# Hardware loops on the sync, scalar, tensor and GpSimd queues replaced by loops unrolled at build time, across all stages of the GNN kernel

A Trainium2 kernel in raw Bass, reviewed for correctness before it was run.

## The reference

~~~python
import numpy as np
import jax
import jax.numpy as jnp
def _softmax(x, axis=-1):
    return jax.nn.softmax(x, axis=axis)
def _gelu(x):
    return jax.nn.gelu(x, approximate=True)
def _silu(x):
    return jax.nn.silu(x)
def _sigmoid(x):
    return jax.nn.sigmoid(x)
def _layernorm(x, axis=-1, eps=1e-05):
    m = jnp.mean(x, axis=axis, keepdims=True)
    v = jnp.var(x, axis=axis, keepdims=True)
    return (x - m) / jnp.sqrt(v + eps)
def _scatter_add(tgt, idx, src, axis=0):
    return tgt.at[idx].add(src)
def _segment_sum(src, seg, n):
    return jax.ops.segment_sum(src, seg, n)
kernel_name = 'mk_gnn_preln_d4_gnn_r8_034a32'
def setup_inputs(seed: int=0):
    np.random.seed(seed)
    _w = jnp.asarray
    def _rec_inputs():
        import jax
        import jax.numpy as jnp
        _gk = jax.random.key(seed)
        x = -0.0003713 + 1 * jax.random.normal(jax.random.fold_in(_gk, 1), (6250, 128), jnp.float32)
        src = jax.random.randint(jax.random.fold_in(_gk, 2), (100000,), 0, 6250, jnp.int32)
        dst = jax.random.randint(jax.random.fold_in(_gk, 3), (100000,), 0, 6250, jnp.int32)
        _o = jnp.argsort(dst, stable=True)
        src = src[_o]
        dst = dst[_o]
        edge_attr_64 = 0.000167468 + 1.0002 * jax.random.normal(jax.random.fold_in(_gk, 11), (100000, 64), jnp.float32)
        edge_weight = jax.random.uniform(jax.random.fold_in(_gk, 13), (100000,), jnp.float32, 0.0, 8)
        edge_weight1 = jax.random.uniform(jax.random.fold_in(_gk, 14), (100000, 1), jnp.float32, 0.0, 1)
        return (x, src, dst, edge_attr_64, edge_weight, edge_weight1)
    x, src, dst, edge_attr_64, edge_weight, edge_weight1 = _rec_inputs()
    def _L0_gnn_setup():
        import jax, jax.numpy as jnp
        import numpy as np
        N_NODES = 12500
        N_EDGES = 200000
        HIDDEN = 128
        N_FILTERS = 64
        CUTOFF = 8.0
        BN_EPS = 0.001
        key = jax.random.key(seed)
        ks = jax.random.split(key, 12)
        x = jax.random.normal(ks[0], (N_NODES, HIDDEN), dtype=jnp.float32)
        edge_index = jax.random.randint(ks[1], (2, N_EDGES), 0, N_NODES, dtype=jnp.int32)
        edge_weight = jax.random.uniform(ks[2], (N_EDGES,), dtype=jnp.float32) * CUTOFF
        edge_attr = jax.random.uniform(ks[3], (N_EDGES, 1), dtype=jnp.float32)
        s = 0.05
        Wf1 = jax.random.normal(ks[4], (1, N_FILTERS), dtype=jnp.float32) * s
        bf1 = jnp.zeros((N_FILTERS,), jnp.float32)
        Wf2 = jax.random.normal(ks[5], (N_FILTERS, N_FILTERS), dtype=jnp.float32) * s
        bf2 = jnp.zeros((N_FILTERS,), jnp.float32)
        Wi1 = jax.random.normal(ks[6], (HIDDEN, HIDDEN), dtype=jnp.float32) * s
        bi1 = jnp.zeros((HIDDEN,), jnp.float32)
        Wi2 = jax.random.normal(ks[7], (HIDDEN, HIDDEN), dtype=jnp.float32) * s
        bi2 = jnp.zeros((HIDDEN,), jnp.float32)
        gamma = jnp.ones((HIDDEN,), jnp.float32)
        beta = jnp.zeros((HIDDEN,), jnp.float32)
        mov_mean = jax.random.normal(ks[8], (HIDDEN,), dtype=jnp.float32) * 0.01
        mov_var = jnp.ones((HIDDEN,), jnp.float32)
        return {'x': x, 'edge_index': edge_index, 'edge_weight': edge_weight, 'edge_attr': edge_attr, 'Wf1': Wf1, 'bf1': bf1, 'Wf2': Wf2, 'bf2': bf2, 'Wi1': Wi1, 'bi1': bi1, 'Wi2': Wi2, 'bi2': bi2, 'gamma': gamma, 'beta': beta, 'mov_mean': mov_mean, 'mov_var': mov_var}
    _L0_gnn_all = _L0_gnn_setup()
    _L0_gnn_in = {k: v for k, v in _L0_gnn_all.items() if k in ('Wf1', 'bf1', 'Wf2', 'bf2', 'Wi1', 'bi1', 'Wi2', 'bi2', 'gamma', 'beta', 'mov_mean', 'mov_var')}
    del _L0_gnn_all
    def _L1_gnn_setup():
        import jax, jax.numpy as jnp
        import numpy as np
        N, E, D, L = (6250, 100000, 128, 2)
        NEG_SLOPE = 0.2
        LN_EPS = 1e-05
        key = jax.random.key(seed)
        ks = jax.random.split(key, 6)
        scale = 1.0 / np.sqrt(D)
        x = jax.random.normal(ks[0], (N, D), dtype=jnp.float32)
        edge_index = jax.random.randint(ks[1], (2, E), 0, N, dtype=jnp.int64)
        W = jax.random.normal(ks[2], (L, D, D), dtype=jnp.float32) * scale
        att_src = jax.random.normal(ks[3], (L, D), dtype=jnp.float32) * scale
        att_dst = jax.random.normal(ks[4], (L, D), dtype=jnp.float32) * scale
        bias = jnp.zeros((L, D), dtype=jnp.float32)
        gamma = jnp.ones((L, D), dtype=jnp.float32)
        beta = jnp.zeros((L, D), dtype=jnp.float32)
        return {'x': x, 'edge_index': edge_index, 'W': W, 'att_src': att_src, 'att_dst': att_dst, 'bias': bias, 'gamma': gamma, 'beta': beta}
    _L1_gnn_all = _L1_gnn_setup()
    _L1_gnn_in = {k: v for k, v in _L1_gnn_all.items() if k in ('W', 'att_src', 'att_dst', 'bias', 'gamma', 'beta')}
    del _L1_gnn_all
    def _L2_gnn_setup():
        import jax, jax.numpy as jnp
        import numpy as np
        N_NODES = 12500
        N_EDGES = 80000
        HID = 128
        EDGE_D = 64
        GLOB_D = 64
        LN_EPS = 1e-05
        def _linear(x, W, b):
            return x @ W.T + b
        key = jax.random.key(seed)
        ks = jax.random.split(key, 16)
        s = lambda d: 1.0 / np.sqrt(d)
        inp = {'node_state': jax.random.normal(ks[0], (N_NODES, HID), jnp.float32), 'edge_index': jax.random.randint(ks[1], (2, N_EDGES), 0, N_NODES, jnp.int64), 'edge_state': jax.random.normal(ks[2], (N_EDGES, EDGE_D), jnp.float32), 'global_state': jax.random.normal(ks[3], (GLOB_D,), jnp.float32), 'Wm1': jax.random.uniform(ks[4], (HID, HID + EDGE_D + GLOB_D), jnp.float32, -s(HID + EDGE_D + GLOB_D), s(HID + EDGE_D + GLOB_D)), 'bm1': jnp.zeros((HID,), jnp.float32), 'Wm2': jax.random.uniform(ks[5], (HID, HID), jnp.float32, -s(HID), s(HID)), 'bm2': jnp.zeros((HID,), jnp.float32), 'Wu1': jax.random.uniform(ks[6], (HID, HID + HID + GLOB_D), jnp.float32, -s(HID + HID + GLOB_D), s(HID + HID + GLOB_D)), 'bu1': jnp.zeros((HID,), jnp.float32), 'Wu2': jax.random.uniform(ks[7], (HID, HID), jnp.float32, -s(HID), s(HID)), 'bu2': jnp.zeros((HID,), jnp.float32), 'ln_g': jnp.ones((HID,), jnp.float32), 'ln_b': jnp.zeros((HID,), jnp.float32)}
        return inp
    _L2_gnn_all = _L2_gnn_setup()
    _L2_gnn_in = {k: v for k, v in _L2_gnn_all.items() if k in ('global_state', 'Wm1', 'bm1', 'Wm2', 'bm2', 'Wu1', 'bu1', 'Wu2', 'bu2', 'ln_g', 'ln_b')}
    del _L2_gnn_all
    def _L3_gnn_setup():
        import jax, jax.numpy as jnp
        import numpy as np
        N = 12500
        E = 400000
        IN = 128
        H = 8
        C = 16
        NEG_SLOPE = 0.2
        key = jax.random.key(seed)
        k1, k2, k3, k4, k5, k6 = jax.random.split(key, 6)
        x = jax.random.normal(k1, (N, IN), dtype=jnp.float32)
        edge_index = jax.random.randint(k2, (2, E), 0, N, dtype=jnp.int32)
        W = jax.random.normal(k3, (IN, H * C), dtype=jnp.float32) / np.float32(np.sqrt(IN))
        att_src = jax.random.normal(k4, (H, C), dtype=jnp.float32) / np.float32(np.sqrt(C))
        att_dst = jax.random.normal(k5, (H, C), dtype=jnp.float32) / np.float32(np.sqrt(C))
        bias = jax.random.normal(k6, (H * C,), dtype=jnp.float32) * 0.01
        return {'x': x, 'edge_index': edge_index, 'W': W, 'att_src': att_src, 'att_dst': att_dst, 'bias': bias}
    _L3_gnn_all = _L3_gnn_setup()
    _L3_gnn_in = {k: v for k, v in _L3_gnn_all.items() if k in ('W', 'att_src', 'att_dst', 'bias')}
    del _L3_gnn_all
    return {'x': x, 'src': src, 'dst': dst, 'edge_attr_64': edge_attr_64, 'edge_weight': edge_weight, 'edge_weight1': edge_weight1, 'L0_gnn_Wf1': _L0_gnn_in['Wf1'], 'L0_gnn_bf1': _L0_gnn_in['bf1'], 'L0_gnn_Wf2': _L0_gnn_in['Wf2'], 'L0_gnn_bf2': _L0_gnn_in['bf2'], 'L0_gnn_Wi1': _L0_gnn_in['Wi1'], 'L0_gnn_bi1': _L0_gnn_in['bi1'], 'L0_gnn_Wi2': _L0_gnn_in['Wi2'], 'L0_gnn_bi2': _L0_gnn_in['bi2'], 'L0_gnn_gamma': _L0_gnn_in['gamma'], 'L0_gnn_beta': _L0_gnn_in['beta'], 'L0_gnn_mov_mean': _L0_gnn_in['mov_mean'], 'L0_gnn_mov_var': _L0_gnn_in['mov_var'], 'L1_gnn_W': _L1_gnn_in['W'], 'L1_gnn_att_src': _L1_gnn_in['att_src'], 'L1_gnn_att_dst': _L1_gnn_in['att_dst'], 'L1_gnn_bias': _L1_gnn_in['bias'], 'L1_gnn_gamma': _L1_gnn_in['gamma'], 'L1_gnn_beta': _L1_gnn_in['beta'], 'L2_gnn_global_state': _L2_gnn_in['global_state'], 'L2_gnn_Wm1': _L2_gnn_in['Wm1'], 'L2_gnn_bm1': _L2_gnn_in['bm1'], 'L2_gnn_Wm2': _L2_gnn_in['Wm2'], 'L2_gnn_bm2': _L2_gnn_in['bm2'], 'L2_gnn_Wu1': _L2_gnn_in['Wu1'], 'L2_gnn_bu1': _L2_gnn_in['bu1'], 'L2_gnn_Wu2': _L2_gnn_in['Wu2'], 'L2_gnn_bu2': _L2_gnn_in['bu2'], 'L2_gnn_ln_g': _L2_gnn_in['ln_g'], 'L2_gnn_ln_b': _L2_gnn_in['ln_b'], 'L3_gnn_W': _L3_gnn_in['W'], 'L3_gnn_att_src': _L3_gnn_in['att_src'], 'L3_gnn_att_dst': _L3_gnn_in['att_dst'], 'L3_gnn_bias': _L3_gnn_in['bias']}
def reference(x, src, dst, edge_attr_64, edge_weight, edge_weight1, L0_gnn_Wf1, L0_gnn_bf1, L0_gnn_Wf2, L0_gnn_bf2, L0_gnn_Wi1, L0_gnn_bi1, L0_gnn_Wi2, L0_gnn_bi2, L0_gnn_gamma, L0_gnn_beta, L0_gnn_mov_mean, L0_gnn_mov_var, L1_gnn_W, L1_gnn_att_src, L1_gnn_att_dst, L1_gnn_bias, L1_gnn_gamma, L1_gnn_beta, L2_gnn_global_state, L2_gnn_Wm1, L2_gnn_bm1, L2_gnn_Wm2, L2_gnn_bm2, L2_gnn_Wu1, L2_gnn_bu1, L2_gnn_Wu2, L2_gnn_bu2, L2_gnn_ln_g, L2_gnn_ln_b, L3_gnn_W, L3_gnn_att_src, L3_gnn_att_dst, L3_gnn_bias):
    import jax
    import jax.numpy as jnp
    def _L0_gnn_ref(x, edge_index, edge_weight, edge_attr, Wf1, bf1, Wf2, bf2, Wi1, bi1, Wi2, bi2, gamma, beta, mov_mean, mov_var):
        import jax, jax.numpy as jnp
        import numpy as np
        N_NODES = 12500
        N_EDGES = 200000
        HIDDEN = 128
        N_FILTERS = 64
        CUTOFF = 8.0
        BN_EPS = 0.001
        row, col = (edge_index[0], edge_index[1])
        scaled = edge_weight * (2.0 / CUTOFF) - 1.0
        h = jnp.tanh(scaled[:, None] @ Wf1 + bf1)
        filters = h @ Wf2 + bf2
        cut = 0.5 * (jnp.cos(edge_weight * jnp.pi / CUTOFF) + 1.0)
        cut = jnp.where(edge_weight <= CUTOFF, cut, 0.0)
        filters = filters * cut[:, None]
        fsum = jnp.sum(filters, axis=-1, keepdims=True)
        messages = x[col] * fsum
        agg = jax.ops.segment_sum(messages, row, num_segments=x.shape[0])
        out = jax.nn.softplus(agg @ Wi1 + bi1) @ Wi2 + bi2
        out = gamma * (out - mov_mean) * jax.lax.rsqrt(mov_var + BN_EPS) + beta
        return out
    def _L1_gnn_ref(x, edge_index, W, att_src, att_dst, bias, gamma, beta):
        import jax, jax.numpy as jnp
        import numpy as np
        N, E, D, L = (6250, 100000, 128, 2)
        NEG_SLOPE = 0.2
        LN_EPS = 1e-05
        n = x.shape[0]
        loops = jnp.arange(n, dtype=edge_index.dtype)
        ei = jnp.concatenate([edge_index, jnp.stack([loops, loops])], axis=1)
        src, dst = (ei[0], ei[1])
        for l in range(W.shape[0]):
            h = x @ W[l]
            a_src = h @ att_src[l]
            a_dst = h @ att_dst[l]
            logit = jax.nn.leaky_relu(a_src[src] + a_dst[dst], NEG_SLOPE)
            m = jax.ops.segment_max(logit, dst, num_segments=n)
            e = jnp.exp(logit - m[dst])
            s = jax.ops.segment_sum(e, dst, num_segments=n)
            alpha = e / s[dst]
            msg = h[src] * alpha[:, None]
            x_att = jax.ops.segment_sum(msg, dst, num_segments=n) + bias[l]
            y = x + x_att
            mu = jnp.mean(y, axis=-1, keepdims=True)
            var = jnp.var(y, axis=-1, keepdims=True)
            x = (y - mu) * jax.lax.rsqrt(var + LN_EPS) * gamma[l] + beta[l]
        return x
    def _L2_gnn_ref(node_state, edge_index, edge_state, global_state, Wm1, bm1, Wm2, bm2, Wu1, bu1, Wu2, bu2, ln_g, ln_b):
        import jax, jax.numpy as jnp
        import numpy as np
        N_NODES = 12500
        N_EDGES = 80000
        HID = 128
        EDGE_D = 64
        GLOB_D = 64
        LN_EPS = 1e-05
        def _linear(x, W, b):
            return x @ W.T + b
        src, dst = (edge_index[0], edge_index[1])
        num_nodes = node_state.shape[0]
        num_edges = edge_state.shape[0]
        g_edges = jnp.broadcast_to(global_state[None, :], (num_edges, GLOB_D))
        msg_in = jnp.concatenate([node_state[src], edge_state, g_edges], axis=-1)
        messages = _linear(jax.nn.relu(_linear(msg_in, Wm1, bm1)), Wm2, bm2)
        aggregated = jax.ops.segment_sum(messages, dst, num_segments=num_nodes)
        degree = jax.ops.segment_sum(jnp.ones((num_edges,), node_state.dtype), dst, num_segments=num_nodes)
        aggregated = aggregated / jnp.maximum(degree, 1.0)[:, None]
        g_nodes = jnp.broadcast_to(global_state[None, :], (num_nodes, GLOB_D))
        upd_in = jnp.concatenate([node_state, aggregated, g_nodes], axis=-1)
        delta = _linear(jax.nn.relu(_linear(upd_in, Wu1, bu1)), Wu2, bu2)
        h = node_state + delta
        mu = jnp.mean(h, axis=-1, keepdims=True)
        var = jnp.mean(jnp.square(h - mu), axis=-1, keepdims=True)
        return (h - mu) * jax.lax.rsqrt(var + LN_EPS) * ln_g + ln_b
    def _L3_gnn_ref(x, edge_index, W, att_src, att_dst, bias):
        import jax, jax.numpy as jnp
        import numpy as np
        N = 12500
        E = 400000
        IN = 128
        H = 8
        C = 16
        NEG_SLOPE = 0.2
        n = x.shape[0]
        h = (x @ W).reshape(n, H, C)
        loop = jnp.arange(n, dtype=edge_index.dtype)
        src = jnp.concatenate([edge_index[0], loop])
        dst = jnp.concatenate([edge_index[1], loop])
        a_src = jnp.einsum('nhc,hc->nh', h, att_src)
        a_dst = jnp.einsum('nhc,hc->nh', h, att_dst)
        alpha = jax.nn.leaky_relu(a_src[src] + a_dst[dst], NEG_SLOPE)
        amax = jax.lax.stop_gradient(jax.ops.segment_max(alpha, dst, num_segments=n))
        ex = jnp.exp(alpha - amax[dst])
        denom = jax.ops.segment_sum(ex, dst, num_segments=n)
        w = ex / (denom[dst] + 1e-16)
        msg = h[src] * w[:, :, None]
        out = jax.ops.segment_sum(msg, dst, num_segments=n)
        return out.reshape(n, H * C) + bias
    edge_index = jnp.stack([src, dst])
    h = jnp.maximum(_layernorm(x, axis=-1), 0.0)
    x = x + _L0_gnn_ref(h, edge_index, edge_weight, edge_weight1, L0_gnn_Wf1, L0_gnn_bf1, L0_gnn_Wf2, L0_gnn_bf2, L0_gnn_Wi1, L0_gnn_bi1, L0_gnn_Wi2, L0_gnn_bi2, L0_gnn_gamma, L0_gnn_beta, L0_gnn_mov_mean, L0_gnn_mov_var)
    h = jnp.maximum(_layernorm(x, axis=-1), 0.0)
    x = x + _L1_gnn_ref(h, edge_index, L1_gnn_W, L1_gnn_att_src, L1_gnn_att_dst, L1_gnn_bias, L1_gnn_gamma, L1_gnn_beta)
    h = jnp.maximum(_layernorm(x, axis=-1), 0.0)
    x = x + _L2_gnn_ref(h, edge_index, edge_attr_64, L2_gnn_global_state, L2_gnn_Wm1, L2_gnn_bm1, L2_gnn_Wm2, L2_gnn_bm2, L2_gnn_Wu1, L2_gnn_bu1, L2_gnn_Wu2, L2_gnn_bu2, L2_gnn_ln_g, L2_gnn_ln_b)
    h = jnp.maximum(_layernorm(x, axis=-1), 0.0)
    x = x + _L3_gnn_ref(h, edge_index, L3_gnn_W, L3_gnn_att_src, L3_gnn_att_dst, L3_gnn_bias)
    return x
_drawn_inputs = setup_inputs
def setup_inputs(seed=0):
    import zlib
    import numpy as np
    out = dict(_drawn_inputs(seed))
    spreads = {'L0_gnn_bf1': (0.0, 0.1),
     'L0_gnn_bf2': (0.0, 0.1),
     'L0_gnn_bi1': (0.0, 0.1),
     'L0_gnn_bi2': (0.0, 0.1),
     'L0_gnn_gamma': (1.0, 0.2),
     'L0_gnn_beta': (0.0, 0.1),
     'L0_gnn_mov_var': (1.0, 0.2),
     'L1_gnn_bias': (0.0, 0.1),
     'L1_gnn_gamma': (1.0, 0.2),
     'L1_gnn_beta': (0.0, 0.1),
     'L2_gnn_bm1': (0.0, 2.0),
     'L2_gnn_bm2': (0.0, 2.0),
     'L2_gnn_bu1': (0.0, 1.118),
     'L2_gnn_bu2': (0.0, 0.374),
     'L2_gnn_ln_g': (1.0, 0.2),
     'L2_gnn_ln_b': (0.0, 0.1)}
    factors = {'edge_attr_64': 8.0,
     'L0_gnn_Wf1': 3.082,
     'L0_gnn_mov_mean': 6.001,
     'L1_gnn_att_dst': 20.063,
     'L2_gnn_Wm1': 5.091,
     'L2_gnn_Wm2': 4.212,
     'L3_gnn_att_dst': 131.228,
     'L3_gnn_bias': 8.0}
    for name, (base, spread) in spreads.items():
        noise = np.random.default_rng([zlib.crc32(name.encode()), seed]).standard_normal(out[name].shape)
        drawn = base * np.exp(spread * noise) if base else spread * noise
        out[name] = jnp.asarray(drawn.astype(out[name].dtype))
    for name, factor in factors.items():
        out[name] = (out[name] * factor).astype(out[name].dtype)
    return out
~~~

## The kernel before

This version passed the check below.

Parts that the change does not touch are left out, as marked.

~~~python
from contextlib import ExitStack, contextmanager
import concourse.bass as bass
from concourse import mybir
F32 = mybir.dt.float32
I32 = mybir.dt.int32
BF16 = mybir.dt.bfloat16
ALU = mybir.AluOpType
ACT = mybir.ActivationFunctionType
AX = mybir.AxisListType
P = 128
N = 6250
E = 100000
D = 128
EA = 64
NF = 64
NODE_TILES = -(-N // P)
NB2 = NODE_TILES + NODE_TILES % 2
GN = 4
NG = -(-NODE_TILES // GN)
NBP = GN * NG
FULL = N // P
REST = N - FULL * P
EP, EC = 128, 784
WHOLE = E // EP
SPILL = E - EP * WHOLE
G = 8
MAX_TILES = (E + NODE_TILES * (P - 1)) // P
NT = -(-MAX_TILES // (2 * G)) * 2 * G
ITERS = NT // (2 * G)
SLOTS = NT * P
MAX_PAIRS = (E + NODE_TILES * (2 * P - 1)) // (2 * P)
NTS = -(-MAX_PAIRS // (4 * G)) * 8 * G
SLOTS_S = NTS * P
NTP = NT + G
DEEP = 4
ROUNDS = ITERS * 2 // DEEP
SC = 14
CHUNKS = 7
NO_NODE = 63 * P
CH = EC // CHUNKS
CR = CH // (2 * SC)
RW = 72
R_DLOC, R_SRC, R_POS, R_W, R_SLOC = 64, 65, 66, 67, 68
AW = D + 8
MW = 132
SKIP = 1 << 20
LN_EPS = 1e-5
BN_EPS = 1e-3
CUTOFF = 8.0
SLOPE = 0.2
PI = 3.141592653589793
class Steps:
    def __init__(self, eng, sem, start=0):
        self.eng, self.sem, self.start, self.n = eng, sem, start, 0
    def then(self, ins):
        ins.then_inc(self.sem, 1)
        self.n += 1
        self.eng.wait_ge(self.sem, self.start + self.n)
def later(i):
    return not (isinstance(i, int) and i == 0)
def looped(eng, n, body):
    body(0, True)
    with eng.Fori(1, n) as i:
        body(i, False)
def written_out(n, body):
    for i in range(n):
        body(i, i == 0)
def gnn(nc, a, out):
    ctx = ExitStack()
    names = [0]
    def sem(name):
        names[0] += 1
        return nc.alloc_semaphore(name=f"{name}_{names[0]}")
    @contextmanager
    def stage_of_work():
        before = nc.snapshot_sems()
        yield
        nc.clear_and_free_semaphores(nc.allocated_since(before))
        nc.all_engine_barrier()
    def dram(name, shape, dt=F32):
        return nc.dram_tensor(name, shape, dt, kind="Internal").ap()
    def sbuf(stack, name, shape, dt=F32):
        names[0] += 1
        return stack.enter_context(nc.sbuf_tensor(f"{name}_{names[0]}", shape, dt))
# ... lines 85 to 89 left out
    with ctx:
        def sb(name, shape, dt=F32):
            return sbuf(ctx, name, shape, dt)
        bank = [ctx.enter_context(nc.psum_tensor(f"bank{i}", [P, 512], F32)) for i in range(8)]
# ... lines 94 to 101 left out
        X = sb("X", [P, NBP, D])
        ACC = sb("ACC", [P, NBP, AW])
        H = sb("H", [P, NBP, AW])
        XI = sb("XI", [P, NBP, D])
        Y = sb("Y", [P, NBP, D])
# ... lines 107 to 159 left out
        def relu(v, then, t):
            then(v.tensor_scalar(t, t, 0.0, None, ALU.max))
        def setup():
            arenas = [[t[:, :, :].rearrange("p b f -> p (b f)"), 0] for t in (Y, XI, H)]
# ... lines 164 to 183 left out
            arenas.append(acc_arena)
            wf2 = tb([P, NF, NF])
            node = [tb([EP, EC], I32) for q in range(2)]
            keys, slots = tb([EP, 2, EC], BF16), tb([EP, 2, EC])
# ... lines 188 to 207 left out
            acc_i = [acc_of_d, acc_of_s]
            wf1, bf1 = tb([P, NF]), tb([P, NF])
            fscale, fbias = tb([P, NF]), tb([P, NF])
            bf2, wf2_sum, bf2_sum = tb([P, NF]), tb([P, NF]), tb([P, 1])
            wm1, wm2, wu1, wu2 = tb([P, 256]), tb([P, D]), tb([P, 320]), tb([P, D])
            half_pi = tb([P, 1])
# ... lines 214 to 219 left out
            with stage_of_work():
# ... lines 221 to 244 left out
                NW = len(vec) + len(mat) + 7 + 9 + len(bias_row)
                with nc.Block() as block:
                    @block.sync
                    def _(sp):
# ... lines 249 to 254 left out
                        sp.dma_start(wt[0:SPILL, WHOLE:WHOLE + 1], spilled(a["edge_weight"])).then_inc(edges_in, 16)
                        sp.dma_start(wf1, a["L0_gnn_Wf1"].to_broadcast([P, NF])).then_inc(edges_in, 16)
                        sp.dma_start(bf1, a["L0_gnn_bf1"].unsqueeze(0).to_broadcast([P, NF])).then_inc(edges_in, 16)
                        sp.dma_start(bf2, a["L0_gnn_bf2"].unsqueeze(0).to_broadcast([P, NF])).then_inc(edges_in, 16)
                        sp.dma_start(wf2, a["L0_gnn_Wf2"].unsqueeze(0).to_broadcast([P, NF, NF])).then_inc(edges_in, 16)
                        for t, v in vec.values():
                            sp.dma_start(t[:, :], v.unsqueeze(0).to_broadcast([P, D])).then_inc(weights_in, 16)
# ... lines 262 to 281 left out
                        msg_v = msg_d.rearrange("(k p j) w -> p k (j w)", p=P, j=G)
                        scatter_rounds = EC // (2 * SC)
                        part = -(-(NTS // G) // scatter_rounds)
                        assert part * scatter_rounds == NTS // G
                        def pad_messages(k, n):
                            sp.dma_start(msg_v[:, bass.ds(k, n), :],
                                         pad_msg.unsqueeze(1).to_broadcast([P, n, G * MW])).then_inc(msgs_padded, 16)
                        def body(i, first):
                            if not first:
                                pad_messages(i * part, part)
                            for h in range(2):
                                if not first:
                                    sp.wait_ge(scattered[h], i * (16 * SC))
                                if h and isinstance(i, int) and i:
                                    at = WHOLE - (EC - SC)
                                    sp.dma_start(rec[h][:, 0:at, 0:EA], attr_v[:, EC - SC:WHOLE, :]).then_inc(attr_in[h], 16)
                                    sp.dma_start(rec[h][0:SPILL, at, 0:EA],
                                                 a["edge_attr_64"][EP * WHOLE:E]).then_inc(attr_in[h], 16)
                                else:
                                    sp.dma_start(rec[h][:, :, 0:EA],
                                                 attr_v[:, bass.ds((2 * i + h) * SC, SC), :]).then_inc(attr_in[h], 16)
                        body(0, True)
                        pad_messages(0, part)
                        with sp.Fori(1, scatter_rounds - 1) as i:
                            body(i, False)
                        body(scatter_rounds - 1, False)
                        sp.wait_ge(msgs_padded, 16 * scatter_rounds)
                    @block.gpsimd
                    def _(pool):
                        st = Steps(pool, steps_p)
                        st.then(pool.memset(ident[:, :], 0.0))
                        st.then(pool.affine_select(out=ident[:, :], in_=ident[:, :], compare_op=ALU.not_equal, fill=1.0,
                                                   base=0, pattern=[[-1, P]], channel_multiplier=1))
                        st.then(pool.tensor_copy(ident_b[:, :], ident[:, :]))
                        st.then(pool.memset(tri[:, :], 1.0))
                        st.then(pool.affine_select(out=tri[:, :], in_=tri[:, :], compare_op=ALU.is_gt, fill=0.0,
                                                   base=0, pattern=[[1, P]], channel_multiplier=-1))
                        st.then(pool.memset(ones[:, :], 1.0))
                        st.then(pool.memset(src_ix[:, NT:NT + DEEP * G], 0))
                        st.then(pool.iota(iota_row[:, :], [[1, P]], base=0, channel_multiplier=0,
                                          allow_small_or_imprecise_dtypes=True))
                        st.then(pool.iota(iota_t[:, :], [[1, NTP]], base=0, channel_multiplier=0,
                                          allow_small_or_imprecise_dtypes=True))
                        st.then(pool.memset(zero1[:, :], 0.0))
                        for t in bias_row:
# ... lines 327 to 335 left out
                        st.then(pool.iota(pr[:, :, R_SRC:R_SRC + 1], [[1, G], [1, 1]], base=0, channel_multiplier=G,
                                          allow_small_or_imprecise_dtypes=True))
                        st.then(pool.memset(pm[:, :, D:D + 1], -1.0))
                        pool.sem_inc(pads, 1)
# ... lines 340 to 348 left out
                        def body(i, first):
                            for h in range(2):
# ... lines 351 to 354 left out
                                    pool.wait_ge(slots_s, i * 2 + h)
                                nc.gpsimd.tensor_tensor(pos[1][:, 0:CH], pos[1][:, 0:CH], cums[h][:, 1, :], ALU.add) \
                                    .then_inc(slots_s, 1)
                        looped(pool, NB2 // 2, body)
                        pool.wait_ge(filled, 16)
                        def scatter(i, h, dmas, columns):
                            pool.wait_ge(attr_in[h], i * 16 + 16 * dmas)
                            pool.sem_inc(tick, 1)
                            pool.wait_ge(meta_in[h], i * 2 + 2)
                            pool.sem_inc(tick, 1)
                            for j in range(columns):
                                pool.indirect_dma_start(rec_d, bass.IndirectOffsetOnAxis(ap=ixs[h][:, j:j + 1], axis=0),
                                                        rec[h][:, j, :], None, bounds_check=SLOTS - 1, oob_is_err=False) \
                                    .then_inc(scattered[h], 16)
                        last, unused = EC // (2 * SC) - 1, EC - WHOLE - 1
                        with pool.Fori(0, last) as i:
                            for h in range(2):
                                scatter(i, h, 1, SC)
                        scatter(last, 0, 1, SC)
                        scatter(last, 1, 2, SC - unused)
                        for h in range(2):
                            pool.wait_ge(scattered[h], 16 * (SC * (last + 1) - (unused if h else 0)))
                    @block.tensor
                    def _(pe):
                        pe.wait_ge(consts, 1)
                        def body(i, first, last=False):
                            for h in range(2):
                                pe.wait_ge(tanh_ready[h], i * 2 + 2)
                                for q in range(2):
                                    ins = nc.tensor.matmul(bank[6 + q][0:EP, 0:EC // 2], diag[h][0:EP, 0:EP],
                                                           th[h][:, q * (EC // 2):(q + 1) * (EC // 2)],
                                                           start=first and h == 0, stop=last and h == 1)
                                ins.then_inc(tanh_used[h], 1)
                        pe.wait_ge(counts_ready, 1)
                        for q in range(2):
                            nc.tensor.matmul(bank[q][:, 0:NB2], tri[0:EP, :], count[q], start=True, stop=True)
                            nc.tensor.matmul(bank[2 + q][:, 0:NB2], ones[0:EP, :], count[q], start=True,
                                             stop=True).then_inc(offs_in_psum, 1)
                        body(0, True)
                        with pe.Fori(1, NF // 2 - 1) as i:
                            body(i, False)
                        body(NF // 2 - 1, False, True)
                        pe.wait_ge(weights_in, 16 * NW)
                        for n, (w, lo, hi) in enumerate(((wm1, 0, 128), (wm1, 128, 192), (wm1, 192, 256), (wm2, 0, 128))):
                            nc.tensor.transpose(bank[4][0:hi - lo, n * P:n * P + P], w[:, lo:hi], ident[:, :]).then_inc(wT_ready, 1)
                        for n, (w, lo, hi) in enumerate(((wu1, 0, 128), (wu1, 128, 256), (wu1, 256, 320), (wu2, 0, 128))):
                            nc.tensor.transpose(bank[5][0:hi - lo, n * P:n * P + P], w[:, lo:hi], ident[:, :]).then_inc(wT_ready, 1)
                        pe.wait_ge(wT_copied, 1)
                        for l in range(3):
                            nc.tensor.transpose(bank[4][:, l * P:l * P + P], wx[l][:, 0:D], ident[:, :]).then_inc(wT_ready, 1)
                        pe.wait_ge(wT_copied, 2)
                        pe.wait_ge(att_ready, 1)
                        for l in range(3):
                            nc.tensor.matmul(bank[5][:, 16 * l:16 * l + 2 * heads_of[l]], wT[l], att[l], start=True,
                                             stop=True).then_inc(wT_ready, 1)
                        pe.wait_ge(filter_taken, 1)
                        pe.wait_ge(wT_copied, 1)
                        nc.tensor.matmul(bank[6][:, 0:P], gs_b, wmcT[:, :], start=True, stop=True)
                        nc.tensor.matmul(bank[7][:, 0:1], wucT[:, :], gs_col[:, :], start=True, stop=True).then_inc(cvec_ready, 1)
                        pe.wait_ge(upto_ready, 1)
                        for q in range(2):
                            nc.tensor.transpose(bank[q][0:NB2, 0:P], upto[q], ident[:, :]).then_inc(upto_turned, 1)
                        for q in range(2):
                            pe.wait_ge(reached_ready, q + 1)
                            for n in range(2):
                                nc.tensor.matmul(bank[2 + n][0:1, 0:NTP // 2], ones[0:NODE_TILES, 0:1],
                                                 reached[0:NODE_TILES, n * (NTP // 2):(n + 1) * (NTP // 2)],
                                                 start=True, stop=True).then_inc(tiles_counted, 1)
                    @block.scalar
                    def _(act):
                        st = Steps(act, steps_a)
                        act.wait_ge(src_keys, 1)
                        def sign_round(i, first):
                            for h in range(2):
# ... lines 429 to 431 left out
                                nc.scalar.activation(equal[2 * h + 1], key[1], ACT.Sign, scale=-1.0,
                                                     bias=sign_at[:, bass.ds(b, 1)],
                                                     accum_out=signs[:, bass.ds(b + 1, 1)]).then_inc(sign_sums, 1)
                        looped(act, NB2 // 2, sign_round)
                        act.wait_ge(filt_ready, 1)
                        def body(i, first):
                            for h in range(2):
# ... lines 439 to 443 left out
                                nc.scalar.activation(th[h], wt, ACT.Tanh, bias=fbias[0:EP, bass.ds(f, 1)],
                                                     scale=fscale[0:EP, bass.ds(f, 1)]).then_inc(tanh_ready[h], 1)
                        looped(act, NF // 2, body)
                        st.then(nc.scalar.activation(cosine, cosine, ACT.Sin, bias=half_pi[0:EP, :], scale=-PI / CUTOFF))
                        act.sem_inc(cos_ready, 1)
# ... lines 449 to 456 left out
                        for l in range(3):
                            st.then(nc.scalar.copy(wT[l], bank[4][:, l * P:l * P + P]))
                        act.sem_inc(wT_copied, 1)
                        def rounds(lo, hi):
                            def body(i, first):
                                for h in range(2):
                                    if first:
                                        act.wait_ge(cleared, 2)
                                    else:
                                        act.wait_ge(scattered[h], i * (16 * SC))
                                    nc.scalar.copy(rec[h][:, :, EA:EA + 5], meta[:, bass.ds((2 * i + h) * SC, SC), :]) \
                                        .then_inc(meta_in[h], 1)
                                    nc.scalar.copy(ixs[h], row[0][:, bass.ds((2 * i + h) * SC, SC)]).then_inc(meta_in[h], 1)
                            if lo == 0:
                                body(0, True)
                            with act.Fori(max(lo, 1), hi) as i:
                                body(i, False)
                        for c in range(CHUNKS - 1):
                            act.wait_ge(chunk_ready, c + 1)
                            rounds(c * CR, (c + 1) * CR)
                        act.wait_ge(wT_ready, 14)
                        for l in range(3):
                            st.then(nc.scalar.copy(wx[l][:, D:D + 2 * heads_of[l]], bank[5][:, 16 * l:16 * l + 2 * heads_of[l]]))
                        act.wait_ge(bnv, 1)
                        st.then(nc.scalar.activation(bn_scale[:, :], bn_scale[:, :], ACT.Sqrt, bias=zero1[:, :]))
                        act.sem_inc(bns, 1)
                        act.wait_ge(chunk_ready, CHUNKS)
                        rounds((CHUNKS - 1) * CR, CHUNKS * CR - 2)
                        act.wait_ge(root_asked, 1)
                        nc.scalar.activation(var[:, :], var[:, :], ACT.Sqrt, bias=zero1[:, :]).then_inc(root_done, 1)
                        rounds(CHUNKS * CR - 2, CHUNKS * CR)
                    @block.vector
                    def _(dve):
# ... lines 490 to 508 left out
                        def count_round(i, first):
                            for h in range(2):
# ... lines 511 to 513 left out
                                v.tensor_scalar(equal[2 * h], key[0], iota_row[0:EP, bass.ds(b, 1)], 0.0,
                                                ALU.is_equal, ALU.add, accum_out=count[0][:, bass.ds(b, 1)]).then_inc(loop_a, 1)
                        written_out(NB2 // 2, count_round)
                        dve.wait_ge(loop_a, NB2)
                        dve.wait_ge(sign_sums, NB2)
# ... lines 519 to 584 left out
                        for i in range(NB2 // 2):
                            slot_round(i, 0, loop_b, i * 12, True)
                        dve.wait_ge(slots_s, NB2)
                        dve.wait_ge(cos_ready, 1)
                        st.then(v.tensor_scalar(cosine, cosine, 0.5, 0.5, ALU.mult, ALU.add))
                        st.then(v.scalar_tensor_tensor(cosine, wt, CUTOFF, cosine, ALU.is_le, ALU.mult))
                        for h in range(2):
                            dve.wait_ge(tanh_used[h], NF // 2)
                        for q in range(2):
                            at = slice(q * (EC // 2), (q + 1) * (EC // 2))
# ... lines 595 to 689 left out
        def node_product(srcs, ws, after, before=None, normed=None, cols=D, w2=None, bias=None, store=None,
# ... lines 691 to 696 left out
            with nc.Block() as block:
# ... lines 698 to 737 left out
                def _(pe):
# ... lines 739 to 750 left out
                    def first(g):
# ... lines 752 to 757 left out
                        ins.then_inc(in_hid, 1)
                    def last(g):
                        if w2 is None:
                            pe.wait_ge(turned_sb, g * k + k)
# ... lines 762 to 808 left out
        def softplus_product(src, w1, bias, w2, before, after):
# ... lines 810 to 816 left out
            with nc.Block() as block:
                @block.vector
                def _(dve):
# ... lines 820 to 832 left out
                    for n in range(2):
                        dve.wait_ge(logs, n + 1)
                        v.scalar_tensor_tensor(flat[0][:, half[n]], flat[0][:, half[n]], 0.0, flat[1][:, half[n]],
                                               ALU.max, ALU.add).then_inc(halves, 1)
                    dve.wait_ge(halves, 2)
                    for g in range(NG):
                        take_product(dve, v, then, g, prod, taken, D, after)
                @block.tensor
                def _(pe):
# ... lines 842 to 849 left out
                    for g in range(NG):
# ... lines 851 to 853 left out
                        if g >= 2:
                            pe.wait_ge(z_out, g - 1)
                            pe.wait_ge(absolute, g - 1)
                        nc.tensor.matmul(bank[2 + g % 2][:, :], w1[:, :], stT[g % 2], start=True, stop=True).then_inc(in_hid, 1)
                    for g in range(NG):
                        pe.wait_ge(halves, 1 if g < half_groups[1] else 2)
# ... lines 860 to 890 left out
        HALVES = ROUNDS * DEEP
# ... lines 892 to 926 left out
        def sum_tiles(pe, n, q, places, onehots, messages, w, added):
            if known(n, places.sets):
                pe.wait_ge(added, (n - places.sets + 1) * G)
            for j in range(G):
                ins = nc.tensor.matmul(places.at(q, j, w), tiles_of_half(onehots)[:, j, :], messages[:, j, 0:w],
                                       start=True, stop=True)
            return ins
        def add_sums(dve, n, q, places, accs, tiles, w, summed, signals, added):
# ... lines 935 to 944 left out
        def layer0_dst_pass():
# ... lines 946 to 952 left out
            with nc.Block() as block:
                @block.sync
                def _(sp):
# ... lines 956 to 964 left out
                    def body(i, first):
                        for h in range(2):
# ... lines 967 to 973 left out
                            elif not first:
                                keep_onehots(i - 1, 1)
                    looped(sp, ITERS, body)
                    keep_onehots(ITERS - 1, 1)
                    for h in range(2):
                        sp.wait_ge(oh_out[h], 16 * ITERS)
                        sp.wait_ge(turned_out[h], 16 * ITERS)
                @block.vector
                def _(dve):
# ... lines 983 to 1014 left out
                    prepare(0, 0)
                    def body(i, last):
                        for h in range(2):
                            nh, step = ahead(h)
                            if not (last and h == 1):
                                prepare(i + step, nh)
                            finish(i, h)
                    body(0, False)
                    for i in range(1, ITERS - 1):
                        body(i, False)
                    body(ITERS - 1, True)
                    for n in range(2):
                        dve.wait_ge(kept[n], ITERS)
                    nc.vector.tensor_copy(src_ix[:, 0:NT].unsqueeze(2), fields[:, :, 1:2])
                    nc.vector.tensor_tensor(X[:, :, :], X[:, :, :], per_col(bank[5][:, 0:D]), ALU.add)
                @block.tensor
                def _(pe):
# ... lines 1032 to 1039 left out
                    def pick(i, h):
# ... lines 1041 to 1043 left out
                        for j in range(G):
                            if j % 4 == 0:
                                pe.wait_ge(ohT_ready, i * 4 + 2 * h + j // 4 + 1)
                            ins = nc.tensor.matmul(bank[2 + j // 4][:, (j % 4) * P:(j % 4) * P + P],
                                                   ohT[h][:, j * P:j * P + P], Hflat[:, bass.ds(at[j] * AW, D)],
                                                   start=True, stop=True)
                        ins.then_inc(pe_done, 1)
                    turn(0, 0).then_inc(pe_done, 1)
                    def body(i, last):
                        for h in range(2):
                            nh, step = ahead(h)
                            if not (last and h == 1):
                                turn(i + step, nh)
                            pick(i, h)
                    body(0, False)
                    with pe.Fori(1, ITERS - 1) as i:
                        body(i, False)
                    body(ITERS - 1, True)
                @block.scalar
                def _(act):
                    nc.scalar.copy(ACC[:, :, :], zero1[:, :].unsqueeze(2).to_broadcast([P, NBP, AW]))
                    def copy_turned(i, h):
                        if later(i):
                            act.wait_ge(turned_out[h], i * 16)
                        act.wait_ge(pe_done, i * 2 + h + 1)
                        for n in range(2):
                            at = slice(n * 512, n * 512 + 512)
                            nc.scalar.copy(ohT[h][:, at], bank[n][:, :]).then_inc(ohT_ready, 1)
                            nc.scalar.copy(ohbT[h][:, at], bank[n][:, :]).then_inc(narrowed, 1)
                    looped(act, ITERS, lambda i, first: [copy_turned(i, h) for h in range(2)])
                @block.gpsimd
                def _(pool):
                    with pool.Fori(0, ITERS) as i:
                        for h in range(2):
                            pool.wait_ge(scaled[h], i * 4 + 4)
                            pool.sem_inc(poolt, 1)
                            for j in range(G):
                                pool.indirect_dma_start(
                                    msg_d, bass.IndirectOffsetOnAxis(ap=ixr[h][:, j:j + 1], axis=0),
                                    rows[h][:, j, 0:MW], None, bounds_check=SLOTS_S - 1, oob_is_err=False).then_inc(sent[h], 16)
                    for h in range(2):
                        pool.wait_ge(sent[h], 16 * G * ITERS)
        gmax, gmax_all = sb("gmax", [P, 8]), sb("gmax_all", [P, 8])
        def layer0_src_pass():
            deep, oh_deep = 8, 4
            msg_in, apart, distance, oh_ready = ([sem(f"{n}{q}") for q in range(deep)] for n in
                                                 ("msg_in", "apart", "distance", "oh_ready"))
            gmax_set = sem("gmax_set")
# ... lines 1092 to 1101 left out
            def pair_at(q, j):
                return bank[4 + q % 2 * 2 + j // 2][:, j % 2 * AW:j % 2 * AW + D]
            with nc.Block() as block:
                @block.sync
                def _(sp):
                    def body(i, first):
                        for q in range(deep):
# ... lines 1109 to 1112 left out
                            sp.dma_start(sent_msgs[q], msg_v[bass.ds(n, 1)].rearrange("k p w -> (k p) w")) \
                                .then_inc(msg_in[q], 16)
                    looped(sp, rounds, body)
                @block.gpsimd
                def _(pool):
                    def body(i, first):
                        for q in others:
# ... lines 1120 to 1125 left out
                            nc.gpsimd.tensor_tensor(tiles_of_half(onehots[q]), iota_row[:, :].unsqueeze(1).to_broadcast([P, G, P]),
                                                    by_tile[q][:, :, D:D + 1].to_broadcast([P, G, P]), ALU.subtract) \
                                .then_inc(apart[q], 1)
                    looped(pool, rounds, body)
                    nc.gpsimd.memset(gmax[:, :], 0.0).then_inc(gmax_set, 1)
                    pool.wait_ge(gmax_set, 1)
                    pool.partition_all_reduce(gmax_all[:, :], gmax[:, :], P, bass.bass_isa.ReduceOp.max).then_inc(gmax_set, 1)
                    pool.wait_ge(gmax_set, 2)
                @block.scalar
                def _(act):
                    def body(i, first):
                        for q in others:
# ... lines 1138 to 1140 left out
                            nc.scalar.activation(onehots[q], onehots[q], ACT.Relu, bias=one1[:, :], scale=-1.0) \
                                .then_inc(oh_ready[q], 1)
                    looped(act, rounds, body)
                @block.vector
                def _(dve):
# ... lines 1146 to 1163 left out
                    def body(i, first):
                        for quad in range(2):
# ... lines 1166 to 1174 left out
                            if not quad:
                                onehot_here(i, by_vector[1])
                    written_out(rounds, body)
                @block.tensor
                def _(pe):
                    def body(i, first):
                        for q in range(deep):
# ... lines 1182 to 1188 left out
                            ins.then_inc(summed, 1)
                    looped(pe, rounds, body)
        def copy_index(r, q, ix_ready):
            nc.scalar.copy(ixr[q][:, :], src_ix[:, bass.ds((r * DEEP + q) * G, G)]).then_inc(ix_ready[q], 1)
        def gather_rows(pool, r, q, first, table, w, summed, signals, ix_ready, rows_in):
            if not first:
                pool.wait_ge(summed, r * DEEP + q - DEEP + signals)
                pool.sem_inc(poolt, 1)
            pool.wait_ge(ix_ready[q], r + 1)
            pool.sem_inc(poolt, 1)
            for j in range(G):
                pool.indirect_dma_start(ring[q][:, j, 0:w], None, table,
                                        bass.IndirectOffsetOnAxis(ap=ixr[q][:, j:j + 1], axis=0)).then_inc(rows_in[q], 16)
        a_dst, den = sb("a_dst", [P, NBP * 8]), sb("den", [P, NBP * 8])
        def by_head(t, heads):
            return t[:, 0:NBP * heads].rearrange("p (b k) -> p b k", k=heads)
        def each_half(eng, body):
            for q in range(DEEP):
                body(0, q, q)
            with eng.Fori(1, ROUNDS - 1) as r:
                for q in range(DEEP):
                    body(r, q, r * DEEP + q)
            for q in range(DEEP):
                body(ROUNDS - 1, q, (ROUNDS - 1) * DEEP + q)
        def exists(n):
            return not isinstance(n, int) or n < HALVES
        def gat_pass(table, heads, meanwhile):
            w, c = D + heads, D // heads
            ad, ps_self, as3 = by_head(a_dst, heads), by_head(den, heads), H[:, :, D:D + heads]
            adc3, rest = (Yflat[:, (2 + n) * G * P:(2 + n) * G * P + NBP * 2 * heads].rearrange("p (b k) -> p b k", k=2 * heads)
                          for n in range(2))
            bound = adc3[:, :, heads:2 * heads]
            parts = adc[:, 0:NBP * 6 * heads].rearrange("p (b t k) -> p b t k", t=3, k=2 * heads)
            maxed, reduced, asked, exped, parts_ready = (
                sem(n) for n in ("maxed", "reduced", "asked", "exped", "parts_ready"))
            def bounds_and_parts(dve, v, then):
                then(v.tensor_reduce(gmax[:, 0:heads], as3.rearrange("p b k -> p k b"), AX.X, ALU.max))
                dve.sem_inc(maxed, 1)
                then(v.tensor_copy(adc3[:, :, 0:heads], ad))
                then(v.tensor_tensor(ps_self, as3, ad, ALU.add))
                then(v.scalar_tensor_tensor(ps_self, ps_self, SLOPE, ps_self, ALU.mult, ALU.max))
                dve.wait_ge(reduced, 1)
                then(v.tensor_tensor(bound, ad, gmax_all[:, 0:heads].unsqueeze(1).to_broadcast([P, NBP, heads]), ALU.add))
                then(v.scalar_tensor_tensor(bound, bound, SLOPE, bound, ALU.mult, ALU.max))
                then(v.tensor_tensor(ps_self, ps_self, bound, ALU.subtract))
                dve.sem_inc(asked, 1)
# ... lines 1235 to 1247 left out
            pe_done, logits, probs, msg_ready, zst, added, node_steps = (
                sem(n) for n in ("pe_done", "logits", "probs", "msg_ready", "zst", "added", "node_steps"))
            with nc.Block() as block:
                @block.sync
                def _(sp):
# ... lines 1253 to 1265 left out
                def _(pool):
                    pool.wait_ge(maxed, 1)
                    pool.partition_all_reduce(gmax_all[:, 0:heads], gmax[:, 0:heads], P, bass.bass_isa.ReduceOp.max) \
                        .then_inc(reduced, 1)
                    looped(pool, ROUNDS, lambda r, first: [gather_rows(pool, r, q, first, table, w, pe_done, 2, ix_ready, rows_in)
                                                           for q in range(DEEP)])
                @block.vector
                def _(dve):
# ... lines 1274 to 1277 left out
                    def half(r, q, n):
# ... lines 1279 to 1288 left out
                        st.then(nc.vector.tensor_tensor(zz, ring[q][:, :, D:w], ps[:, :, 0:heads], ALU.add))
                        st.then(nc.vector.scalar_tensor_tensor(zz, zz, SLOPE, zz, ALU.mult, ALU.max))
                        st.then(nc.vector.tensor_tensor(zz, zz, ps[:, :, heads:2 * heads], ALU.subtract))
                        nc.vector.tensor_scalar(zz, zz, 0.0, None, ALU.min).then_inc(logits, 1)
                        if known(n, 1):
                            add_sums(dve, n - 1, q - 1, two_sets, sums[0:1], acc_of_d, w, pe_done, n + 1, added)
                        if heads > 1:
                            dve.wait_ge(probs, (n + 1) * exps)
                            split = "p j (k c) -> p j k c"
                            nc.vector.tensor_tensor(ring[q][:, :, 0:D].rearrange(split, c=c),
                                                    ring[q][:, :, 0:D].rearrange(split, c=c),
                                                    weights(q).unsqueeze(3).to_broadcast([P, G, heads, c]),
                                                    ALU.mult).then_inc(msg_ready, 1)
                    for n in range(HALVES):
                        half(n // DEEP, n % DEEP, n)
                    add_sums(dve, HALVES - 1, DEEP - 1, two_sets, sums[0:1], acc_of_d, w, pe_done, HALVES + 1, added)
                @block.scalar
                def _(act):
# ... lines 1307 to 1328 left out
                def _(pe):
                    def pick(r, q, n):
                        at = node_tiles(mybir.EngineType.PE, tile_of_d, n)
                        pe.wait_ge(turned_in[q], r * 16 + 16)
                        for j in range(G):
                            ins = nc.tensor.matmul(picks(q)[:, j * 6 * heads:(j + 1) * 6 * heads],
                                                   ohbT[q][:, j * P:j * P + P], adc[:, bass.ds(at[j] * (6 * heads), 6 * heads)],
                                                   start=True, stop=True)
                        return ins
                    pe.wait_ge(parts_ready, 1)
# ... lines 1339 to 1617 left out
def kernel(**inputs):
# ... lines 1619 to 1624 left out
    for name, value in inputs.items():
# ... lines 1626 to 1629 left out
        args[name] = nc.dram_tensor(f"in_{name}_dram", v.shape, _mybir.dt.from_np(v.dtype), kind="ExternalInput").ap()
    out = nc.dram_tensor("out_0_dram", (N, D), F32, kind="ExternalOutput").ap()
# ... lines 1632 to 1635 left out
~~~

## The change

The change removes the remaining `Fori` loops, so that every engine's instruction stream is written out in full when the kernel is built. `looped` and `each_half` become plain Python loops, and the explicit `Fori` blocks in setup, the scatter and the layer 0 destination pass become `range` loops with the same bounds. Loop indices are then integers everywhere, which removes loop branches and the register-held offsets made from those indices. The work done, the semaphores and the buffers are meant to stay as they were.

~~~diff
--- before.py
+++ after.py
@@ -58,14 +58,12 @@
         self.eng.wait_ge(self.sem, self.start + self.n)
 def later(i):
     return not (isinstance(i, int) and i == 0)
 def looped(eng, n, body):
-    body(0, True)
-    with eng.Fori(1, n) as i:
-        body(i, False)
-def written_out(n, body):
     for i in range(n):
         body(i, i == 0)
+def written_out(n, body):
+    looped(None, n, body)
 def gnn(nc, a, out):
     ctx = ExitStack()
     names = [0]
     def sem(name):
@@ -301,9 +299,9 @@
                                     sp.dma_start(rec[h][:, :, 0:EA],
                                                  attr_v[:, bass.ds((2 * i + h) * SC, SC), :]).then_inc(attr_in[h], 16)
                         body(0, True)
                         pad_messages(0, part)
-                        with sp.Fori(1, scatter_rounds - 1) as i:
+                        for i in range(1, scatter_rounds - 1):
                             body(i, False)
                         body(scatter_rounds - 1, False)
                         sp.wait_ge(msgs_padded, 16 * scatter_rounds)
                     @block.gpsimd
@@ -366,9 +364,9 @@
                                 pool.indirect_dma_start(rec_d, bass.IndirectOffsetOnAxis(ap=ixs[h][:, j:j + 1], axis=0),
                                                         rec[h][:, j, :], None, bounds_check=SLOTS - 1, oob_is_err=False) \
                                     .then_inc(scattered[h], 16)
                         last, unused = EC // (2 * SC) - 1, EC - WHOLE - 1
-                        with pool.Fori(0, last) as i:
+                        for i in range(0, last):
                             for h in range(2):
                                 scatter(i, h, 1, SC)
                         scatter(last, 0, 1, SC)
                         scatter(last, 1, 2, SC - unused)
@@ -390,9 +388,9 @@
                             nc.tensor.matmul(bank[q][:, 0:NB2], tri[0:EP, :], count[q], start=True, stop=True)
                             nc.tensor.matmul(bank[2 + q][:, 0:NB2], ones[0:EP, :], count[q], start=True,
                                              stop=True).then_inc(offs_in_psum, 1)
                         body(0, True)
-                        with pe.Fori(1, NF // 2 - 1) as i:
+                        for i in range(1, NF // 2 - 1):
                             body(i, False)
                         body(NF // 2 - 1, False, True)
                         pe.wait_ge(weights_in, 16 * NW)
                         for n, (w, lo, hi) in enumerate(((wm1, 0, 128), (wm1, 128, 192), (wm1, 192, 256), (wm2, 0, 128))):
@@ -468,9 +466,9 @@
                                         .then_inc(meta_in[h], 1)
                                     nc.scalar.copy(ixs[h], row[0][:, bass.ds((2 * i + h) * SC, SC)]).then_inc(meta_in[h], 1)
                             if lo == 0:
                                 body(0, True)
-                            with act.Fori(max(lo, 1), hi) as i:
+                            for i in range(max(lo, 1), hi):
                                 body(i, False)
                         for c in range(CHUNKS - 1):
                             act.wait_ge(chunk_ready, c + 1)
                             rounds(c * CR, (c + 1) * CR)
@@ -1055,9 +1053,9 @@
                             if not (last and h == 1):
                                 turn(i + step, nh)
                             pick(i, h)
                     body(0, False)
-                    with pe.Fori(1, ITERS - 1) as i:
+                    for i in range(1, ITERS - 1):
                         body(i, False)
                     body(ITERS - 1, True)
                 @block.scalar
                 def _(act):
@@ -1072,9 +1070,9 @@
                             nc.scalar.copy(ohbT[h][:, at], bank[n][:, :]).then_inc(narrowed, 1)
                     looped(act, ITERS, lambda i, first: [copy_turned(i, h) for h in range(2)])
                 @block.gpsimd
                 def _(pool):
-                    with pool.Fori(0, ITERS) as i:
+                    for i in range(0, ITERS):
                         for h in range(2):
                             pool.wait_ge(scaled[h], i * 4 + 4)
                             pool.sem_inc(poolt, 1)
                             for j in range(G):
@@ -1202,15 +1200,10 @@
         a_dst, den = sb("a_dst", [P, NBP * 8]), sb("den", [P, NBP * 8])
         def by_head(t, heads):
             return t[:, 0:NBP * heads].rearrange("p (b k) -> p b k", k=heads)
         def each_half(eng, body):
-            for q in range(DEEP):
-                body(0, q, q)
-            with eng.Fori(1, ROUNDS - 1) as r:
-                for q in range(DEEP):
-                    body(r, q, r * DEEP + q)
-            for q in range(DEEP):
-                body(ROUNDS - 1, q, (ROUNDS - 1) * DEEP + q)
+            for n in range(HALVES):
+                body(n // DEEP, n % DEEP, n)
         def exists(n):
             return not isinstance(n, int) or n < HALVES
         def gat_pass(table, heads, meanwhile):
             w, c = D + heads, D // heads
~~~

## The check

The check is the build for the chip, then a run in the instruction-level simulator with its race detector on. The run must end, and the outputs must be finite and agree with the reference within bounds. The ways it can end:

A. it passes
B. a data race: two accesses to the same memory (SBUF, PSUM or DRAM) that nothing orders, a PSUM bank conflict among them
C. a semaphore race: a wait that different increments can meet, or an increment or clear that is not ordered with a wait and can change what the wait sees
D. deadlock or hang: instructions wait on each other for ever, whether the build finds the cycle, the simulator stops, or the run times out
E. NaN or inf turns up in an output or on the way
F. wrong values: finite, but they differ from the reference by more than the check allows
G. a read of memory that was never written or still holds another tile's data, or an access out of bounds
H. the build refuses the kernel: no space, an operand or instruction that the hardware rules do not allow, or a check of the builder such as low-precision accumulation
I. the chip stops the program with an error

## The review, before the run

The trip counts carry over. `looped` ran body(0) and then 1..n-1, and still does. `each_half` covered rounds 0, 1..ROUNDS-2 and ROUNDS-1, and now covers n = 0..HALVES-1 with HALVES = 104 and DEEP = 4, which is the same sequence. What can differ is any code that asks whether its index is an integer.

**Helpers that test the index type.**
- `later(i)` is false only for the integer 0, so it is unchanged for 1 and above.
- `exists(n)` compares integers with HALVES, which is exact.
- `known` is not shown, but the vector engine already called it with integers through `for n in range(HALVES)`.
- The scalar engine's `rounds(lo, hi)` and the tensor engine's filter body take explicit flags.

**Edge-attribute load in setup (least trust).** The sync body holds `if h and isinstance(i, int) and i:`. Under `sp.Fori(1, scatter_rounds - 1)` the index was not an integer. The branch was therefore taken only by the explicit `body(scatter_rounds - 1, False)`, the ragged last round. With `for i in range(1, scatter_rounds - 1)` the index is a nonzero integer in every middle round, so h = 1 takes the last-round branch each time.

The numbers are WHOLE = 781, SPILL = 32, EC = 784, SC = 14, scatter_rounds = 28 and `at` = 781 - 770 = 11. In rounds 1..26, `rec[1]` is now loaded with two DMAs. One brings columns 770..780 into 0..10, and the other brings the 32 spilled edges into column 11. The intended load was columns (2i+1)·14 onward. Each of the two DMAs adds 16 to `attr_in[1]`.

The consumer was not changed to match. `scatter(i, h, 1, SC)` waits with `pool.wait_ge(attr_in[h], i * 16 + 16 * dmas)`, where dmas = 1.
- Round 0 leaves `attr_in[1]` at 16.
- In round 1 the wait is for 32, while two DMAs in flight each add 16 and take the count to 48. Either DMA, or a mixture of their per-engine completions, can satisfy it. The Trainium skill's DMA page says that DMAs on one queue do not complete in order, and that two in-flight DMAs sharing a semaphore can pass a wait early.
- In round 2 the wait is for 48, which round 1 alone reaches. The scatter can then read `rec[1]` while round 2's load writes it. The surplus grows by 16 each round.

The first defect reached is the round 1 wait, which different increments can meet. The unordered read of `rec[1]` by `indirect_dma_start` follows immediately. Without a race detector the result would be finite but wrong, because nearly half the edges would carry attributes from the tail columns.

**Hang.** The last wait is `attr_in[1]` ≥ 27·16 + 32 = 464, and the total is 16 + 27·32 = 880. `scattered[1]` still gains 14·16 in each of rounds 0 to 26. Nothing blocks.

**Uninitialised reads.** Columns 12 and 13 of `rec[1]` were written in round 0, so they are stale, not unwritten.

**Checked and sound.**
- `attr_in[0]` keeps one DMA per round, with waits of 16(i+1).
- `meta_in[h]` gets two increments per round against a wait of 2i+2.
- The scalar copies write columns 64..68 of `rec`, disjoint from the attribute load into 0..63.
- `pad_messages` is still called once for each of rounds 0..27, and `msgs_padded` is waited for at its full total.
- The filter accumulation still has one `start` and one `stop` per bank.
- In layer 0, `scaled[h]` is waited for at 4i+4 for i = 0..51, as before.
- `gather_rows` keeps its first-round exception.

**Build.** The unrolled GpSimd queue has 782 attribute scatters, 832 message scatters and 832 gathers per gather pass. That is long, but no line shown puts a limit on it. Integer slices were already used in the peeled trips.

Chances: A 2%, B 28%, C 60%, D 2%, E 1%, F 4%, G 1%, H 2%, I 0%.

Forecast: C

## The result

The version failed with a semaphore race.

~~~text
SemaphoreRace: Pool (I-712) waits for semaphore $101 attr_in1_63 >= 32, which can be met by SP (I-110) (incremented it to 32) and also by SP (I-111) (incremented it to 48): on hardware the wait may pass after either.
~~~

## The repair

A later version passed the same check. Against the failing version:

~~~diff
--- before.py
+++ after.py
@@ -284,19 +284,19 @@
                         def pad_messages(k, n):
                             sp.dma_start(msg_v[:, bass.ds(k, n), :],
                                          pad_msg.unsqueeze(1).to_broadcast([P, n, G * MW])).then_inc(msgs_padded, 16)
                         def body(i, first):
                             if not first:
                                 pad_messages(i * part, part)
                             for h in range(2):
                                 if not first:
                                     sp.wait_ge(scattered[h], i * (16 * SC))
-                                if h and isinstance(i, int) and i:
+                                if h and i == scatter_rounds - 1:
                                     at = WHOLE - (EC - SC)
                                     sp.dma_start(rec[h][:, 0:at, 0:EA], attr_v[:, EC - SC:WHOLE, :]).then_inc(attr_in[h], 16)
                                     sp.dma_start(rec[h][0:SPILL, at, 0:EA],
                                                  a["edge_attr_64"][EP * WHOLE:E]).then_inc(attr_in[h], 16)
                                 else:
                                     sp.dma_start(rec[h][:, :, 0:EA],
                                                  attr_v[:, bass.ds((2 * i + h) * SC, SC), :]).then_inc(attr_in[h], 16)
                         body(0, True)
                         pad_messages(0, part)
~~~

## Why

The fault is a branch that used the type of its index to recognise the last round. In the sync engine's attribute load the line is `if h and isinstance(i, int) and i:`.

Before the change, the middle rounds ran under `with sp.Fori(1, scatter_rounds - 1) as i:`, where the index was not a Python integer. Round 0 was an integer but zero. The branch was therefore taken only in `body(scatter_rounds - 1, False)`, the ragged last round, which needs two DMAs.

After the change the middle rounds come from `for i in range(1, scatter_rounds - 1):`. Every `i` from 1 to 26 is now a nonzero integer, so for h = 1 each of those rounds takes the last-round branch.

The arithmetic of the message follows:
- Round 0 issues one DMA for h = 1 and takes `attr_in[1]` to 16.
- SP starts round 1's load into `rec[1]` only after `sp.wait_ge(scattered[h], i * (16 * SC))`, which is 224. Round 0's wait for 16 is therefore unambiguous.
- Round 1 issues two DMAs, which the tool shows as I-110 (to 32) and I-111 (to 48).
- Pool still calls `scatter(i, h, 1, SC)`, whose wait is `i * 16 + 16 * dmas`. The value 32 occurs only at i = 1, so I-712 is Pool's round 1 wait.

Nothing orders Pool's wait between the two DMAs. It can pass after one of them while the other is still in flight, and this is what the tool reports.

Two further consequences follow from the code but were not seen, because the one message printed names only this race. Round 2 waits for 48, which round 1 alone reaches, so its scatter could read `rec[1]` before round 2's load has landed. The data would also be wrong, since rounds 1 to 26 would load columns 770 to 780 and the 32 spilled edges instead of columns from (2i+1)·14.

The repair changes one line, to `if h and i == scatter_rounds - 1:`. The branch now depends on the round number. For h = 1, rounds 0 to 26 each issue one DMA of the intended columns, so the count after round i is 16(i+1), as Pool's wait expects. Round 27 starts at 432, and its two DMAs bring the count to 464, which is what `scatter(last, 1, 2, SC - unused)` waits for.

This is a cure, not a silenced check, because it restores both the counts and the addresses. Raising Pool's wait to allow for two DMAs would have satisfied the counting and left the wrong columns in place (not run).

The rest of the unrolling is not part of the fault. The repair diff leaves `looped`, `each_half` and the other `range` loops alone, and that version passed.

The evidence does not settle whether the comparison against the reference would have failed in a run without the race detector. The code makes that very likely.

## On a chip

It would do harm on a chip. By the code, rounds 1 to 26 load the wrong edge attributes into `rec[1]` whatever the timing. The Trainium skill's page "DMA: Bandwidth & Descriptors" also says that when two DMAs in flight share a semaphore, a wait can pass before the earlier one has fully landed, so the scatter could send stale rows as well.

## The review in hindsight

The review was right. The deciding step was to go through the code that tests the index type and ask which rounds newly satisfy `isinstance(i, int) and i`. It followed that branch to the consumer and set 16 after round 0 against a wait of 32 that two increments, to 32 and 48, can meet. The wait for 32 and the increments to 32 and 48 are the values in the tool's message.

It also separated the semaphore race from the data race that comes with it, and placed the first defect at round 1's wait. It did not quote the SP wait on `scattered[h]`, which is the line that shows why round 0's wait is not already ambiguous.

One detail is loose. It says the affected edges "would carry attributes from the tail columns", but columns 12 and 13 of `rec[1]`, and column 11 outside the first 32 partitions, would hold round 0's data. This does not touch the forecast.

## What to carry to other kernels

When a hardware loop is unrolled into a Python loop, search the bodies for every test of the index's type. Where a branch used "is an integer" to mean "peeled first or last trip", that test becomes true on every unrolled trip; write the condition on the trip number instead.
For each branch that changes how many DMAs a trip issues, recount the increments against the consumer's wait formula at trips 0, 1 and last. If two DMAs in flight can each carry a semaphore to or past the waited value, the wait does not prove that either one has landed.
